# Graph max-aggregation layer with normalisation and a routed feed-forward block

A Trainium2 kernel in raw Bass, and a series of changes to it. Each change is traced through the code, then its result is given.

Every engine runs its own static stream; `positions()` gives ten stages of `NS` positions, so that a batch is normalised and prepared in stage s, aggregated in stage s + 1 and sent through the feed-forward layers in stage s + 2. For six of the eight row tiles the scalar and tensor engines turn the adjacency into `mask`, `at` and `rank`, the vector engine makes one-hot matrices from the ranks, and `fold_slot` and `merge` keep the running maximum that ends in `aggT`. For the two hub tiles the vector engine finds the first 25 neighbours, and gpsimd gathers their rows from the DRAM `table` by `idx`. `tile_again` holds a second path that computes a single tile from its adjacency. Counting semaphores, drains on the vector engine and small rings of buffers order all of this.

## The inputs

The reference program's inputs, by name, type and shape:

~~~text
x: float32 [8, 1024, 128]
adj: int32 [8, 1024, 1024]
L0_gnn_W: float32 [256, 128]
L0_gnn_b: float32 [128]
L0_ffn_route_id: int32 [64]
L0_ffn_Wi: float32 [256, 128]
L0_ffn_bi: float32 [256]
L0_ffn_Wr: float32 [2, 16, 256, 256]
L0_ffn_br: float32 [2, 16, 256]
L0_ffn_Ws: float32 [2, 1, 256, 256]
L0_ffn_bs: float32 [2, 1, 256]
L0_ffn_Wo: float32 [128, 256]
L0_ffn_bo: float32 [128]
~~~

## The kernel

This version passes the check below. Parts that the changes do not touch are left out, as marked.

~~~python
from contextlib import ExitStack
import concourse.bass as bass
from concourse import mybir
F32 = mybir.dt.float32
BF16 = mybir.dt.bfloat16
I32 = mybir.dt.int32
ALU = mybir.AluOpType
ACT = mybir.ActivationFunctionType
AX_X = mybir.AxisListType.X
P = 128
TOPK = 25
ROUNDS = 4
EPS = 1e-5
NEG_BIG = -3.0e38
HUBS = 2
SPLITS = 3
CHUNKS = 2
AHEAD = 3
RING = 4
HALF = 13
GROUPS = [(0, 1), (1, 1), (2, 2), (4, 2), (6, 2)]
CAPS = [[9, 8, 7, 7, 7, 7],
# ... lines 23 to 26 left out
def slot_order():
    def of(many):
        return [(g, r, sum(c >= r for c in CAPS[g])) for g in range(len(GROUPS)) if GROUPS[g][1] == many
                for r in range(1, CAPS[g][0] + 1)]
    two, one = of(2), of(1)
    order = two[:len(two) - len(one)]
    for a, b in zip(two[len(two) - len(one):], one):
        order += [a, b]
    return order
SLOTS = slot_order()
NS = len(SLOTS)
def gnn_ffn_program(nc, x, adj, gnn_W, gnn_b, route_id, Wi, bi, Wr, br, Ws, bs, Wo, bo, out):
    B, N, C = x.shape
    IT = N // P
    T = B * IT
    TT = IT - HUBS
    COLS = TT * P
    CW = COLS // CHUNKS
    HID = Wi.shape[0]
    HC = HID // P
    L, NE = Wr.shape[0], Wr.shape[1]
    E1 = NE + 1
    NB = L * NE + L + 1
    NG = len(GROUPS)
    BANK = 512
    SMALL = 7 + 2 * SPLITS
    TABROW = N + P
    WROW = HC * HID + HC
    ZROWS = 16
    ZEROS = -(-B * TABROW // (P * ZROWS))
    NW = L * E1
    CAP_RUNS = [(g, t, t + n, CAPS[g][t]) for g in range(NG) for t in range(TT)
                for n in [sum(c == CAPS[g][t] for c in CAPS[g][t:])] if t == 0 or CAPS[g][t] != CAPS[g][t - 1]]
    CONSTS = NG + 9
    assert HC == 2 and L == 2 and all(w == TT for _, _, w in SLOTS[0:2])
    ORDER = [2, 3, 4, 5, 6, 7, 0, 1]
    TR_AT = {3: 0, 4: 1, 5: 2, 6: 3, 7: 4, 8: 5}
    PICK_AT = {9: (0, 0), 10: (0, 1), 11: (1, 0), 12: (1, 1)}
    MOST_AT = {11: 0, 13: 1}
    RANK_AT = {14 + jt: jt for jt in range(IT)}
    TOP_AT = [9, 10, 11, 13, 14, 15, 16, 18, 19, 20, 21, 23, 24, 25, 26, 27]
    REDUCE_AT = {5: (0, 0), 12: (0, 1), 17: (1, 0), 22: (1, 1)}
    W_AT = {12: [(0, 0), (0, 1)], 13: [(1, 0), (1, 1)]}
    LAYER_AT = [{14 + i: i for i in range(IT)}, {22 + i: i for i in range(IT)}]
    OUT_AT = {30: 0, 31: 1}
    WEIGHTS_AT = [4 + m if m < 6 else NS + m - 6 for m in range(NW)]
# ... lines 73 to 77 left out
    table = nc.dram_tensor("feature_table", [B * TABROW, C], F32, kind="Internal").ap()
    table_b = table.rearrange("(b r) c -> b r c", b=B)
    folded = nc.dram_tensor("folded_weights", [L * E1, P, WROW], F32, kind="Internal").ap()
    wr_t = Wr.rearrange("l e (j p) d -> (l e) p j d", p=P)
    ws_t = Ws.rearrange("l s (j p) d -> (l s) p j d", p=P)
    with ExitStack() as ctx:
        def sb(name, shape, dt=F32):
            return ctx.enter_context(nc.sbuf_tensor(name, shape, dt))
        def pb(name, shape, dt=F32):
            return ctx.enter_context(nc.psum_tensor(name, shape, dt))
        def sem(name):
            return ctx.enter_context(nc.semaphore(name))
        ident = sb("ident", [P, P])
        identb = sb("identb", [P, P], BF16)
        before = sb("before", [P, P], BF16)
        onesb = sb("onesb", [P, P], BF16)
        pick = sb("pick", [P, IT, NG + 1], BF16)
        down = sb("down", [P, N])
        ranks = sb("ranks", [P, 32])
        base = sb("base", [P, B])
        lane = sb("lane", [P, 1])
        spread = sb("spread", [P, TOPK])
        caps = sb("caps", [NG + 1, B, TT])
        gw = sb("gw", [P, 2, C])
        bias_rows = sb("bias_rows", [SPLITS, 2, BANK // C, C], BF16)
        wiT = sb("wiT", [P, HID])
        woT = sb("woT", [P, HC, C])
        biasT = sb("biasT", [P, HC, NB])
        bias = sb("bias", [P, E1, L, HC])
        route_f = sb("route_f", [1, 2, T])
        route = sb("route", [1, T], I32)
# ... lines 109 to 115 left out
        newton = sb("newton", [P, 2, IT])
        xn = sb("xn", [P, 3, IT, C])
        rest = sb("rest", [P, IT, C])
        xsplit = sb("xsplit", [P, 2, SPLITS, IT, C], BF16)
        adj_sb = sb("adj_sb", [P, 4, N], I32)
        mask = sb("mask", [P, 2, N], BF16)
        at = sb("at", [P, IT, COLS], BF16)
        rank = sb("rank", [P, 2, IT, COLS], BF16)
        onehot = sb("onehot", [P, RING, 2, COLS], BF16)
        acc = sb("acc", [P, 2, COLS])
        aggT = sb("aggT", [P, COLS])
        most = sb("most", [NG + 1, B * TT])
        overb = sb("overb", [NG + 1, B * TT], BF16)
        over = sb("over", [1, B * TT], I32)
        over_any = sb("over_any", [1, 1], I32)
        score = sb("score", [P, HUBS, N])
        top = sb("top", [P, HUBS, 8 * ROUNDS])
        idx = sb("idx", [P, 2, HUBS, TOPK], I32)
        floor = sb("floor", [P, 2, HUBS])
        gath = sb("gath", [P, TOPK, C])
# ... lines 136 to 154 left out
        NIN = 4
        NST = 4
# ... lines 157 to 189 left out
        s_tr = sem("s_tr")
        s_at = sem("s_at")
        s_cnt = sem("s_cnt")
        s_most = sem("s_most")
        s_rank = sem("s_rank")
        s_q = sem("s_q")
        s_onehot = sem("s_onehot")
        s_slot = sem("s_slot")
        s_max = sem("s_max")
        s_agg = sem("s_agg")
        s_idx = sem("s_idx")
        s_gathA = sem("s_gathA")
        s_gathB = sem("s_gathB")
        s_redA = sem("s_redA")
        s_redB = sem("s_redB")
        s_hub = sem("s_hub")
        s_nT = sem("s_nT")
        s_nTc = sem("s_nTc")
        s_gnn = sem("s_gnn")
# ... lines 209 to 247 left out
        def positions():
            for s in range(B + 2):
                for p in range(NS):
                    yield s, p
        def weights_at(s, p, late):
            at_ = s * NS + p - late
            return [m for m in range(NW) if WEIGHTS_AT[m] == at_]
        def matrix(m):
            return (m, NE) if m < L else ((m - L) // NE, (m - L) % NE)
# ... lines 257 to 272 left out
        def _(sp):
            def load_x(b):
                sp.dma_start(xs[:, b % 3, :, :], x_t[b]).then_inc(s_x[b % 3], 16)
            def load_adj(b, q):
                sp.dma_start(adj_sb[:, q % 4, :], adj_t[b * IT + ORDER[q]]).then_inc(s_adj[q % 4], 16)
            def load_w(m):
                sp.dma_start(w_in[m % NIN], ws_t[m] if m < L else wr_t[m - L]).then_inc(s_wload[m % NIN], 16)
# ... lines 280 to 297 left out
            for s, p in positions():
# ... lines 299 to 310 left out
                if s < B:
                    if 3 <= p < 5:
                        sp.wait_ge(s_mask, s * TT + p - 2)
                        load_adj(s, p + 1)
                    if 5 <= p < 7:
                        sp.wait_ge(s_mask, s * TT + p - 2)
                        load_adj(s, p + 1)
                    if p == 11 and s + 1 < B:
                        sp.wait_ge(s_mask, s * TT + TT)
                        load_adj(s + 1, 0)
                        load_adj(s + 1, 1)
                        if s >= 2:
                            sp.wait_ge(s_var2, s - 1)
                        load_x(s + 1)
                        for h in range(HUBS):
                            sp.wait_ge(s_scored, s * HUBS + h + 1)
                            load_adj(s + 1, 2 + h)
                    if p == 13:
                        if s == 0:
                            sp.wait_ge(s_zero, 16 * ZEROS)
                        sp.wait_ge(s_xn, s + 1)
                        sp.dma_start(table_b[s, 0:N, :].rearrange("(t p) c -> p t c", p=P), xn[:, s % 3, :, :]
                                     ).then_inc(s_tab[s % 2], 16)
                for m in weights_at(s, p, 1):
                    if m + NIN < NW:
                        sp.wait_ge(s_wT, m + 1)
                        load_w(m + NIN)
                if 0 <= k < B:
                    if 15 <= p < 15 + IT:
# ... lines 340 to 351 left out
            def tile_again(t, b, one, dma):
                sp.dma_start(adj_sb[:, 0, :], adj_t[bass.ds(t, 1)].rearrange("a p n -> (a p) n")).then_inc(r_adj, 16)
                sp.dma_start(xs[:, 0, 0, :], x_rows[bass.ds(t, 1)].rearrange("a p c -> (a p) c")).then_inc(r_x, 16)
                e = sp.value_load(route[0:1, bass.ds(t, 1)], min_val=0, max_val=NE)
                for l in range(L):
                    sp.dma_start(wst[:, l, :], folded[bass.ds(e + l * E1, 1)].rearrange("a p w -> (a p) w")
                                 ).then_inc(r_w[l], 16)
                sp.wait_ge(s_const, CONSTS)
                sp.wait_ge(r_y, one)
                sp.dma_start(out_rows[bass.ds(t, 1)].rearrange("a p c -> (a p) c"), y[:, 0, :]).then_inc(r_stored, 16)
                sp.wait_ge(s_const, CONSTS)
                sp.wait_ge(r_stored, dma)
            again(sp, tile_again)
        @block.gpsimd
        def _(pool):
# ... lines 367 to 370 left out
            pool.affine_select(out=ident[:, :], in_=ident[:, :], compare_op=ALU.not_equal, fill=1.0,
                               base=0, pattern=[[-1, P]], channel_multiplier=1).then_inc(s_memset, 1)
            pool.affine_select(out=before[:, :], in_=onesb[:, :], compare_op=ALU.is_gt, fill=0.0,
                               base=0, pattern=[[1, P]], channel_multiplier=-1).then_inc(s_memset, 1)
            pool.wait_ge(s_memset, 5)
            pool.affine_select(out=before[:, :], in_=before[:, :], compare_op=ALU.not_equal, fill=256.0,
                               base=0, pattern=[[1, P]], channel_multiplier=-1).then_inc(s_const, 1)
            pool.tensor_copy(identb[:, :], ident[:, :]).then_inc(s_const, 1)
            for g, (first, many) in enumerate(GROUPS):
                pool.memset(pick[:, first:first + many, g:g + 1], 1.0).then_inc(s_const, 1)
            pool.memset(pick[:, :, NG:NG + 1], 1.0).then_inc(s_const, 1)
            pool.iota(down[:, :], [[-1, N]], N, channel_multiplier=0,
                      allow_small_or_imprecise_dtypes=True).then_inc(s_const, 1)
            pool.iota(ranks[:, :], [[1, 32]], 1, channel_multiplier=0,
                      allow_small_or_imprecise_dtypes=True).then_inc(s_const, 1)
            pool.iota(base[:, :], [[TABROW, B]], N, channel_multiplier=0,
                      allow_small_or_imprecise_dtypes=True).then_inc(s_const, 1)
            pool.iota(lane[:, :], [[1, 1]], 0, channel_multiplier=1,
                      allow_small_or_imprecise_dtypes=True).then_inc(s_const, 1)
            pool.memset(gath[:, 0:ZROWS, :], 0.0).then_inc(s_const, 1)
            pool.memset(caps[:, :, :], float(TOPK)).then_inc(s_const, 1)
            pool.wait_ge(s_const, CONSTS)
            for q in range(4):
                pool.wait_ge(s_adj[q], 16)
            for z in range(0, B * TABROW, P * ZROWS):
                rows = min(ZROWS, (B * TABROW - z) // P)
                pool.dma_start(table[z:z + P * rows].rearrange("(p t) c -> p t c", p=P), gath[:, 0:rows, :]
                               ).then_inc(s_zero, 16)
            for g, t0, t1, cap in CAP_RUNS:
                pool.affine_select(out=caps[:, :, t0:t1], in_=caps[:, :, t0:t1], compare_op=ALU.not_equal,
                                   fill=float(cap), base=-g, pattern=[[0, B], [0, t1 - t0]], channel_multiplier=1)
                pool.drain()
            pool.wait_ge(s_zero, 16 * ZEROS)
            def first_rest(b):
                pool.wait_ge(s_hi, b + 1)
                pool.tensor_tensor(rest[:, :, :], xn[:, b % 3, :, :], xsplit[:, b % 2, 0],
                                   ALU.subtract).then_inc(s_rest, 1)
            def second_rest(b):
                pool.wait_ge(s_mid, b + 1)
                pool.tensor_tensor(xsplit[:, b % 2, 2], rest[:, :, :], xsplit[:, b % 2, 1],
                                   ALU.subtract).then_inc(s_split, 1)
            def gather(b, h, entries, signal, reduced):
                pool.wait_ge(s_idx, b * HUBS + h + 1)
                if b + h > 0:
                    pool.wait_ge(reduced, b * HUBS + h)
                pool.wait_ge(s_tab[b % 2], 16 * (b // 2 + 1))
                for j in entries:
                    pool.indirect_dma_start(gath[:, j, :], None, table,
                                            bass.IndirectOffsetOnAxis(ap=idx[:, b % 2, h, j:j + 1], axis=0)
                                            ).then_inc(signal, 16)
# ... lines 421 to 429 left out
            def tile_again(t, b, one, dma):
                pool.wait_ge(s_const, CONSTS)
                pool.wait_ge(r_idx, one)
                for j in range(TOPK):
                    pool.indirect_dma_start(gath[:, j, :], None, table,
                                            bass.IndirectOffsetOnAxis(ap=idx[:, 0, 0, j:j + 1], axis=0)
                                            ).then_inc(r_gath, 16)
            again(pool, tile_again)
        @block.scalar
        def _(act):
            act.wait_ge(s_const, CONSTS)
            def normalise(to, source, t):
                return act.activation(to, source, ACT.Identity, bias=shift1[:, t], scale=rstd1[:, t])
            def finish(k, p):
                if p == 0:
                    for g in range(2):
                        act.wait_ge(s_nT, 3 * k + g + 1)
                        act.activation(xnT[:, 4 * g:4 * g + 4, :].rearrange("p t c -> p (t c)"),
                                       ffn_ps[1 - g][:, :], ACT.Copy).then_inc(s_nTc, 1)
                if p == 1:
                    act.wait_ge(s_nT, 3 * k + 3)
                    act.activation(hubT[:, :, :].rearrange("p t c -> p (t c)"), ffn_ps[1][:, 0:HUBS * C],
                                   ACT.Copy).then_inc(s_nTc, 1)
                if p == 7:
                    act.wait_ge(s_var2, k + 1)
                    act.activation(std2[:, :], mv2[:, :, 1], ACT.Sqrt).then_inc(s_std2, 1)
                if p in (8, 9):
                    g = p - 8
                    if k > 0:
                        act.wait_ge(s_out[g], 16 * k)
                    act.wait_ge(s_norm2, k + 1)
                    for i in range(4 * g, 4 * g + 4):
                        ins = act.activation(h0[:, i, :], x1[:, i, :], ACT.Identity, bias=shift2[:, i:i + 1],
                                             scale=r2[:, i:i + 1])
                    ins.then_inc(s_h0, 1)
                if p in (10, 11):
                    g = p - 10
                    act.wait_ge(s_h0T, 2 * k + g + 1)
                    act.activation(h0T[:, 4 * g:4 * g + 4, :].rearrange("p t c -> p (t c)"),
                                   ffn_ps[1 - g][:, :], ACT.Copy).then_inc(s_h0c, 1)
                for g, j in W_AT.get(p, []):
                    act.wait_ge(s_in, 4 * k + 2 * g + j + 1)
                    act.activation(hT[:, 0, j, 4 * g:4 * g + 4, :].rearrange("p t c -> p (t c)"),
                                   ffn_ps[1 - j][:, :], ACT.Relu, bias=biasT[:, j, NB - 1:NB]).then_inc(s_inr, 1)
                for l in range(L):
                    if p in LAYER_AT[l]:
                        i = LAYER_AT[l][p]
                        act.wait_ge(s_l[l], k * IT + i + 1)
                        for j in range(HC):
                            ins = act.activation(hT[:, 1 - l, j, i, :], ffn_ps[(i + 1) % 2][:, j * P:(j + 1) * P],
                                                 ACT.Relu, bias=wst[:, i, HC * HID + j:HC * HID + j + 1])
                        ins.then_inc(s_r[l], 1)
            def prepare(s, p):
                if p in TR_AT:
                    n = TR_AT[p]
                    act.wait_ge(s_tr, s * TT + n + 1)
                    act.activation(at[:, :, n * P:(n + 1) * P],
                                   prep_ps[n % 2][:, :].rearrange("p (j i) -> p j i", j=IT),
                                   ACT.Square).then_inc(s_at, 1)
                if p in RANK_AT:
                    jt = RANK_AT[p]
                    for c in range(CHUNKS):
                        act.wait_ge(s_rank, 2 * IT * s + 2 * jt + c + 1)
                        if jt == 0 and c == 0 and s >= 2:
                            act.wait_ge(s_agg, s - 1)
                        act.activation(rank[:, s % 2, jt, c * CW:(c + 1) * CW], prep_f[c][:, 0:CW],
                                       ACT.Copy, bias=-255.0).then_inc(s_q, 1)
                if p == 2:
                    act.wait_ge(s_var1, s + 1)
                    act.activation(std[:, :], mv[:, :, 1], ACT.Sqrt).then_inc(s_std1, 1)
                if 9 <= p < 13:
                    if p == 9:
                        act.wait_ge(s_norm1, s + 1)
                        if s >= 3:
                            act.wait_ge(s_rest, s - 2)
                            act.wait_ge(s_tab[(s - 3) % 2], 16 * ((s - 3) // 2 + 1))
                            act.wait_ge(s_nT, 3 * (s - 2))
                    for i in range(2 * (p - 9), 2 * (p - 9) + 2):
                        t = s * IT + i
                        ins = normalise(xn[:, s % 3, i, :], xs[:, s % 3, i, :], slice(t, t + 1))
                    if p == 12:
                        ins.then_inc(s_xn, 1)
                if p == 13:
                    act.wait_ge(s_xn, s + 1)
                    if s >= 2:
                        act.wait_ge(s_agg, s - 1)
                    act.activation(xsplit[:, s % 2, 0], xn[:, s % 3, :, :], ACT.Copy).then_inc(s_hi, 1)
                if p == 22:
                    act.wait_ge(s_rest, s + 1)
                    act.activation(xsplit[:, s % 2, 1], rest[:, :, :], ACT.Copy).then_inc(s_mid, 1)
            for s, p in positions():
                for m in weights_at(s, p, 2):
                    l, e = matrix(m)
                    act.wait_ge(s_wfold, m + 1)
                    act.dma_start(folded[l * E1 + e], wst[:, m % NST, :]).then_inc(s_wstore[m % NST], 16)
                if s < B and 2 <= p < 2 + TT:
                    n = p - 2
                    q = ORDER.index(n + HUBS)
                    act.wait_ge(s_adj[q % 4], 32 * s + 16 * (q // 4 + 1))
                    if n >= 2 or s > 0:
                        act.wait_ge(s_tr, s * TT + n - 1)
                    act.activation(mask[:, n % 2, :], adj_sb[:, q % 4, :], ACT.Sign).then_inc(s_mask, 1)
                if 2 <= s:
                    finish(s - 2, p)
                if s < B:
                    prepare(s, p)
            def tile_again(t, b, one, dma):
                one_tile = bass.ds(t, 1)
                act.wait_ge(s_const, CONSTS)
                act.wait_ge(r_x, dma)
                normalise(rest[:, 0, :], xs[:, 0, 0, :], one_tile).then_inc(r_xn, 1)
                act.wait_ge(s_const, CONSTS)
                act.wait_ge(r_T, one)
                act.activation(xnT[:, 0, :], ffn_ps[0][:, 0:C], ACT.Copy)
                act.activation(hubT[:, 0, :], ffn_ps[1][:, 0:C], ACT.Copy).then_inc(r_Tc, 1)
                act.wait_ge(s_const, CONSTS)
                act.wait_ge(r_var, one)
                act.activation(std2[:, 0:1], mv2[:, 0, 1:2], ACT.Sqrt).then_inc(r_std, 1)
                act.wait_ge(s_const, CONSTS)
                act.wait_ge(r_h0T, one)
                act.activation(h0T[:, 0, :], ffn_ps[1][:, 0:C], ACT.Copy).then_inc(r_h0c, 1)
                act.wait_ge(s_const, CONSTS)
                act.wait_ge(r_in, one)
                for j in range(HC):
                    ins = act.activation(hT[:, 0, j, 0, :], slot_ps[0][:, j * P:(j + 1) * P], ACT.Relu,
                                         bias=biasT[:, j, NB - 1:NB])
                ins.then_inc(r_inr, 1)
                for l in range(L):
                    act.wait_ge(s_const, CONSTS)
                    act.wait_ge(r_l[l], one)
                    for j in range(HC):
                        ins = act.activation(hT[:, 1 - l, j, 0, :], ffn_ps[l][:, j * P:(j + 1) * P], ACT.Relu,
                                             bias=wst[:, l, HC * HID + j:HC * HID + j + 1])
                    ins.then_inc(r_r[l], 1)
            again(act, tile_again)
        @block.tensor
        def _(pe):
            pe.wait_ge(s_const, CONSTS)
            def start_with_bias(bank, which):
                pe.matmul(bank, onesb[0:SPLITS, :], bias_rows[:, which].rearrange("p t c -> p (t c)"),
                          start=True, stop=False)
            def slot(b, p):
# ... lines 572 to 577 left out
                if n >= 2:
                    pe.wait_ge(s_max, n - 1)
                for j in range(many):
                    for part in range(SPLITS):
# ... lines 582 to 587 left out
            def finish(k, p):
# ... lines 589 to 599 left out
                if p == 1:
                    pe.wait_ge(s_nTc, 3 * k + 1)
                    pe.wait_ge(s_hub, HUBS * (k + 1))
                    for h in range(HUBS):
                        mm = pe.transpose(ffn_ps[1][:, h * P:(h + 1) * P], hub[:, h, :], ident[:, :])
                    mm.then_inc(s_nT, 1)
                if 2 <= p < 6:
                    g, first = (p - 2) // 2, 2 * (p - 2)
                    if p == 2:
                        pe.wait_ge(s_nTc, 3 * k + 3)
                        pe.wait_ge(s_agg, k + 1)
                    if p % 2 == 0:
                        start_with_bias(ffn_ps[g][:, :], 0)
                    for i in (first, first + 1):
                        o = ffn_ps[g][:, (i % 4) * P:(i % 4 + 1) * P]
                        a = hubT[:, i, :] if i < HUBS else aggT[:, (i - HUBS) * P:(i - HUBS + 1) * P]
                        pe.matmul(o, xnT[:, i, :], gw[:, 0, :], start=False, stop=False)
                        mm = pe.matmul(o, a, gw[:, 1, :], start=False, stop=(i % 4 == 3))
                    if p % 2 == 1:
                        mm.then_inc(s_gnn, 1)
                if p in (10, 11):
                    g = p - 10
                    pe.wait_ge(s_h0, 2 * k + g + 1)
                    for i in range(4):
                        mm = pe.transpose(ffn_ps[1 - g][:, i * P:(i + 1) * P], h0[:, 4 * g + i, :], ident[:, :])
                    mm.then_inc(s_h0T, 1)
                for g, j in W_AT.get(p, []):
# ... lines 627 to 630 left out
                    pe.matmul(ffn_ps[1 - j][:, :], wiT[:, j * P:(j + 1) * P],
                              h0T[:, 4 * g:4 * g + 4, :].rearrange("p t c -> p (t c)"),
                              start=True, stop=True).then_inc(s_in, 1)
                for l in range(L):
                    if p in LAYER_AT[l]:
# ... lines 636 to 659 left out
            def prepare(s, p):
                if p in TR_AT:
                    n = TR_AT[p]
                    pe.wait_ge(s_mask, s * TT + n + 1)
                    if n >= 2:
                        pe.wait_ge(s_at, s * TT + n - 1)
                    elif s > 0:
                        pe.wait_ge(s_q, 2 * IT * s)
                    for jt in range(IT):
                        mm = pe.transpose(prep_ps[n % 2][:, jt * P:(jt + 1) * P],
                                          mask[:, n % 2, jt * P:(jt + 1) * P], identb[:, :])
                    mm.then_inc(s_tr, 1)
                if p in PICK_AT:
                    c, part = PICK_AT[p]
                    pe.wait_ge(s_at, (s + 1) * TT)
                    for jt in range(part * IT // 2, (part + 1) * IT // 2):
                        mm = pe.matmul(prep_f[c][0:NG + 1, 0:CW], pick[:, jt, :], at[:, jt, c * CW:(c + 1) * CW],
                                       start=(jt == 0), stop=(jt == IT - 1))
                    if part == 1:
                        mm.then_inc(s_cnt, 1)
                if p in RANK_AT:
                    jt = RANK_AT[p]
                    second = [f for f, many in GROUPS if many == 2 and f + 1 == jt]
                    for c in range(CHUNKS):
                        if jt == 0:
                            pe.wait_ge(s_most, CHUNKS * s + c + 1)
                        else:
                            pe.wait_ge(s_q, 2 * IT * s + 2 * jt + c - 1)
                        cols = slice(c * CW, (c + 1) * CW)
                        mm = pe.matmul(prep_f[c][:, 0:CW], before[:, :], at[:, jt, cols],
                                       start=True, stop=not second)
                        if second:
                            mm = pe.matmul(prep_f[c][:, 0:CW], onesb[:, :], at[:, jt - 1, cols],
                                           start=False, stop=True)
                        mm.then_inc(s_rank, 1)
# ... lines 695 to 724 left out
            def tile_again(t, b, one, dma):
# ... lines 726 to 745 left out
                for l in range(L):
# ... lines 747 to 754 left out
                    mm.then_inc(r_l[l], 1)
                pe.wait_ge(s_const, CONSTS)
                pe.wait_ge(r_r[L - 1], one)
                start_with_bias(slot_ps[1][:, 0:BANK], 1)
# ... lines 759 to 764 left out
        def _(dve):
            def step(ins):
                dve.drain()
            dve.wait_ge(s_const, CONSTS)
            def newton_rstd(out_r, v, sd, tmp):
                r, e = tmp[:, 0, :], tmp[:, 1, :]
                step(dve.reciprocal(r, sd))
                step(dve.tensor_tensor(e, r, r, ALU.mult))
                step(dve.tensor_tensor(e, e, v, ALU.mult))
                step(dve.tensor_scalar(e, e, -0.5, 1.5, ALU.mult, ALU.add))
                step(dve.tensor_tensor(out_r, r, e, ALU.mult))
            def one_hot(n):
                b, p = divmod(n, NS)
                g, r, wide = SLOTS[p]
                first, many = GROUPS[g]
                if r == 1:
                    dve.wait_ge(s_q, 2 * IT * b + 2 * (first + many))
                dve.tensor_scalar(onehot[:, n % RING, 0:many, 0:wide * P],
                                  rank[:, b % 2, first:first + many, 0:wide * P], ranks[:, r - 1:r], None,
                                  ALU.is_equal).then_inc(s_onehot, 1)
            def fold_slot(b, p):
                n = b * NS + p
                cols = SLOTS[p][2] * P
                dve.wait_ge(s_slot, n + 1)
                if p < 2:
                    dve.tensor_scalar(acc[:, p, :], slot_ps[n % 2][:, 0:cols], 0.0, None, ALU.max).then_inc(s_max, 1)
                else:
                    dve.tensor_tensor(acc[:, p % 2, 0:cols], slot_ps[n % 2][:, 0:cols], acc[:, p % 2, 0:cols],
                                      ALU.max).then_inc(s_max, 1)
            def merge(b):
                dve.drain()
                if b > 0:
                    dve.wait_ge(s_gnn, 2 * b)
                dve.tensor_tensor(aggT[:, :], acc[:, 0, :], acc[:, 1, :], ALU.max).then_inc(s_agg, 1)
                dve.drain()
            def prepare(s, p):
                own = slice(s * IT, (s + 1) * IT)
                if p in (0, 1):
                    if p == 0:
                        dve.wait_ge(s_x[s % 3], 16 * (s // 3 + 1))
                    for i in range(4 * p, 4 * p + 4):
                        dve.bn_stats(stats[:, i, :], xs[:, s % 3, i, :])
                if p == 2:
                    dve.drain()
                    for i in range(IT):
                        dve.bn_aggr(mv[:, i, :], stats[:, i, :])
                    dve.drain()
                    dve.tensor_scalar(mv[:, :, 1], mv[:, :, 1], EPS, None, ALU.add).then_inc(s_var1, 1)
                if p == 3:
                    dve.wait_ge(s_std1, s + 1)
                    newton_rstd(rstd1[:, own], mv[:, :, 1], std[:, :], newton)
                    dve.scalar_tensor_tensor(out=shift1[:, own], in0=mv[:, :, 0], scalar=-1.0, in1=rstd1[:, own],
                                             op0=ALU.mult, op1=ALU.mult).then_inc(s_norm1, 1)
                if p in MOST_AT:
                    c = MOST_AT[p]
                    dve.wait_ge(s_cnt, CHUNKS * s + c + 1)
                    t0 = s * TT + c * TT // CHUNKS
                    dve.tensor_reduce(most[:, t0:t0 + TT // CHUNKS],
                                      prep_f[c][0:NG + 1, 0:CW].rearrange("p (t i) -> p t i", i=P),
                                      AX_X, ALU.max).then_inc(s_most, 1)
                if p in TOP_AT:
                    top_piece(s, TOP_AT.index(p))
            def top_piece(s, n):
                h = n % HUBS
                if n < HUBS:
                    q = ORDER.index(h)
                    dve.wait_ge(s_adj[q % 4], 32 * s + 16 * (q // 4 + 1))
                    dve.scalar_tensor_tensor(out=score[:, h, :], in0=adj_sb[:, q % 4, :], scalar=0.0,
                                             in1=down[:, :], op0=ALU.not_equal,
                                             op1=ALU.mult).then_inc(s_scored, 1)
                    return
                r, what = divmod(n // HUBS - 1, 2)
                dve.drain()
                if what == 0:
                    dve.max(top[:, h, 8 * r:8 * r + 8], score[:, h, :])
                else:
                    dve.match_replace(score[:, h, :], top[:, h, 8 * r:8 * r + 8], score[:, h, :], 0.0)
                if what == 0 and r == ROUNDS - 1:
                    dve.drain()
                    if s >= 2:
                        dve.wait_ge(s_hub, HUBS * (s - 1))
                    dve.tensor_scalar(floor[:, s % 2, h:h + 1], top[:, h, TOPK:TOPK + 1], 0.0, NEG_BIG,
                                      ALU.is_gt, ALU.mult)
                    dve.tensor_scalar(spread[:, :], top[:, h, 0:TOPK], 0.0, lane[:, 0:1], ALU.is_equal, ALU.mult)
                    dve.drain()
                    dve.scalar_tensor_tensor(out=idx[:, s % 2, h, :], in0=spread[:, :], scalar=base[:, s:s + 1],
                                             in1=top[:, h, 0:TOPK], op0=ALU.add, op1=ALU.subtract
                                             ).then_inc(s_idx, 1)
            def larger(to, a, c):
                ins = dve.tensor_tensor(to, a, c, ALU.max)
                dve.drain()
                return ins
            def reduce_half(b, h, part):
                n = b * HUBS + h + 1
                if part == 0:
                    dve.wait_ge(s_gathA, 16 * HALF * n)
                    larger(gath[:, 0:6, :], gath[:, 0:6, :], gath[:, 6:12, :])
                    larger(gath[:, 0:3, :], gath[:, 0:3, :], gath[:, 3:6, :])
                    larger(gath[:, 0, :], gath[:, 0, :], gath[:, 1, :])
                    larger(gath[:, 0, :], gath[:, 0, :], gath[:, 2, :])
                    larger(half_max[:, :], gath[:, 0, :], gath[:, 12, :]).then_inc(s_redA, 1)
                else:
                    dve.wait_ge(s_gathB, 16 * (TOPK - HALF) * n)
                    larger(gath[:, 13:19, :], gath[:, 13:19, :], gath[:, 19:25, :])
                    larger(gath[:, 13:16, :], gath[:, 13:16, :], gath[:, 16:19, :])
                    larger(gath[:, 13, :], gath[:, 13, :], gath[:, 14, :])
                    larger(gath[:, 13, :], gath[:, 13, :], gath[:, 15, :])
                    larger(half_max[:, :], gath[:, 13, :], half_max[:, :]).then_inc(s_redB, 1)
                    if b > 0:
                        dve.wait_ge(s_nT, 3 * b)
                    dve.tensor_scalar(hub[:, h, :], half_max[:, :], floor[:, b % 2, h:h + 1], None,
                                      ALU.max).then_inc(s_hub, 1)
            def split_biases():
                part = [bias_rows[:, :, p, :] for p in range(2)]
# ... lines 879 to 893 left out
            def fold_weights(m):
# ... lines 895 to 928 left out
                else:
                    dve.tensor_tensor(o, ffn_ps[m % 2][:, :], wsI[:, l, :], ALU.add).then_inc(s_wfold, 1)
            def finish(k, p):
                if p in (4, 6):
                    g = (p - 4) // 2
                    dve.wait_ge(s_gnn, 2 * k + g + 1)
                    dve.scalar_tensor_tensor(out=x1[:, 4 * g:4 * g + 4, :].rearrange("p t c -> p (t c)"),
                                             in0=ffn_ps[g][:, :], scalar=0.0,
                                             in1=xs[:, k % 3, 4 * g:4 * g + 4, :].rearrange("p t c -> p (t c)"),
                                             op0=ALU.max, op1=ALU.add)
                    dve.drain()
                    for i in range(4 * g, 4 * g + 4):
                        dve.bn_stats(st2[:, i, :], x1[:, i, :])
                if p == 7:
                    dve.drain()
                    for i in range(IT):
                        dve.bn_aggr(mv2[:, i, :], st2[:, i, :])
                    dve.drain()
                    dve.tensor_scalar(mv2[:, :, 1], mv2[:, :, 1], EPS, None, ALU.add).then_inc(s_var2, 1)
                if p == 8:
                    dve.wait_ge(s_std2, k + 1)
                    newton_rstd(r2[:, :], mv2[:, :, 1], std2[:, :], newton)
                    dve.scalar_tensor_tensor(out=shift2[:, :], in0=mv2[:, :, 0], scalar=-1.0, in1=r2[:, :],
                                             op0=ALU.mult, op1=ALU.mult).then_inc(s_norm2, 1)
                if p in (31, 32):
                    g = p - 31
                    dve.wait_ge(s_o, 2 * k + g + 1)
                    dve.tensor_tensor(y[:, 4 * g:4 * g + 4, :].rearrange("p t c -> p (t c)"), ffn_ps[1 - g][:, :],
                                      x1[:, 4 * g:4 * g + 4, :].rearrange("p t c -> p (t c)"),
                                      ALU.add).then_inc(s_y, 1)
            for s, p in positions():
                if 1 <= s <= B:
                    fold_slot(s - 1, p)
                ahead = (s - 1) * NS + p + AHEAD
                if 0 <= ahead < B * NS:
                    one_hot(ahead)
                if 1 <= s <= B and p == NS - 1:
                    merge(s - 1)
                if 2 <= s:
                    finish(s - 2, p)
                if s < B:
                    prepare(s, p)
                if 1 <= s <= B and p in REDUCE_AT:
                    reduce_half(s - 1, *REDUCE_AT[p])
                for m in weights_at(s, p, 1):
                    fold_weights(m)
                if (s, p) == (B, 0):
# ... lines 976 to 980 left out
            step(dve.tensor_reduce(most[0:1, 0:1], prep_f[0][0:1, 0:B * TT], AX_X, ALU.max))
            dve.tensor_scalar(over_any[:, :], most[0:1, 0:1], 0.5, None, ALU.is_gt).then_inc(s_over, 1)
            gathered = dve.alloc_register("gathered")
            dve.reg_mov(gathered, 0)
            def tile_again(t, b, one, dma):
                dve.reg_add(gathered, gathered, 16 * TOPK)
                dve.wait_ge(s_const, CONSTS)
                dve.wait_ge(r_adj, dma)
                step(dve.scalar_tensor_tensor(out=score[:, 0, :], in0=adj_sb[:, 0, :], scalar=0.0, in1=down[:, :],
# ... lines 990 to 995 left out
                step(dve.tensor_scalar(idx[:, 0, 0, :], top[:, 0, 0:TOPK], -1.0, base[:, bass.ds(b, 1)],
                                       ALU.mult, ALU.add).then_inc(r_idx, 1))
                dve.wait_ge(s_const, CONSTS)
                dve.wait_ge(r_gath, gathered)
                step(dve.tensor_reduce(half_max[:, :], gath[:, :, :].rearrange("p k c -> p c k"), AX_X, ALU.max))
                step(dve.tensor_scalar(hub[:, 0, :], half_max[:, :], floor[:, 0, 0:1], None, ALU.max
                                       ).then_inc(r_hub, 1))
                dve.wait_ge(s_const, CONSTS)
                dve.wait_ge(r_gnn, one)
                step(dve.scalar_tensor_tensor(out=x1[:, 0, :], in0=ffn_ps[0][:, 0:C], scalar=0.0,
# ... lines 1006 to 1018 left out
_INS = ['x', 'adj', 'L0_gnn_W', 'L0_gnn_b', 'L0_ffn_route_id', 'L0_ffn_Wi', 'L0_ffn_bi', 'L0_ffn_Wr', 'L0_ffn_br',
        'L0_ffn_Ws', 'L0_ffn_bs', 'L0_ffn_Wo', 'L0_ffn_bo']
_OUTS = [((8, 1024, 128), 'float32')]
def kernel(**inputs):
# ... lines 1023 to 1028 left out
    for name in _INS:
        a = _np.ascontiguousarray(inputs[name])
        arrays[f"in_{name}_dram"] = a
        args.append(nc.dram_tensor(f"in_{name}_dram", a.shape, _mybir.dt.from_np(a.dtype), kind="ExternalInput").ap())
    for i, (shape, dtype) in enumerate(_OUTS):
        dt = _mybir.dt.from_np(_np.dtype(dtype))
        args.append(nc.dram_tensor(f"out_{i}_dram", shape, dt, kind="ExternalOutput").ap())
# ... lines 1036 to 1040 left out
~~~

## The check

Each version is built for the chip and then run in the instruction-level simulator with its race detector on. The run must end, and the outputs must be finite and agree with the reference within bounds. A version can fail by a data race (a PSUM bank conflict among them), a semaphore race, a deadlock, NaN or inf, wrong values, a read of memory that it has not written, or a refusal by the build. The simulator fills memory that was never written with NaN and refuses most reads of bytes that still belong to an earlier tile.

## Change 1, to the kernel above

This one passes the check and is taken as given; a later change starts from it.

~~~diff
--- before.py
+++ after.py
@@ -845,11 +845,9 @@
                         dve.wait_ge(s_hub, HUBS * (s - 1))
                     dve.tensor_scalar(floor[:, s % 2, h:h + 1], top[:, h, TOPK:TOPK + 1], 0.0, NEG_BIG,
                                       ALU.is_gt, ALU.mult)
-                    dve.tensor_scalar(spread[:, :], top[:, h, 0:TOPK], 0.0, lane[:, 0:1], ALU.is_equal, ALU.mult)
                     dve.drain()
-                    dve.scalar_tensor_tensor(out=idx[:, s % 2, h, :], in0=spread[:, :], scalar=base[:, s:s + 1],
-                                             in1=top[:, h, 0:TOPK], op0=ALU.add, op1=ALU.subtract
-                                             ).then_inc(s_idx, 1)
+                    dve.tensor_scalar(idx[:, s % 2, h, :], top[:, h, 0:TOPK], -1.0, base[:, s:s + 1],
+                                      ALU.mult, ALU.add).then_inc(s_idx, 1)
             def larger(to, a, c):
                 ins = dve.tensor_tensor(to, a, c, ALU.max)
                 dve.drain()
~~~

## Change 2, to the kernel above

~~~diff
--- before.py
+++ after.py
@@ -122,8 +122,7 @@
         at = sb("at", [P, IT, COLS], BF16)
         rank = sb("rank", [P, 2, IT, COLS], BF16)
         onehot = sb("onehot", [P, RING, 2, COLS], BF16)
-        acc = sb("acc", [P, 2, COLS])
-        aggT = sb("aggT", [P, COLS])
+        aggT = sb("aggT", [P, 2, COLS])
         most = sb("most", [NG + 1, B * TT])
         overb = sb("overb", [NG + 1, B * TT], BF16)
         over = sb("over", [1, B * TT], I32)
@@ -196,7 +195,6 @@
         s_onehot = sem("s_onehot")
         s_slot = sem("s_slot")
         s_max = sem("s_max")
-        s_agg = sem("s_agg")
         s_idx = sem("s_idx")
         s_gathA = sem("s_gathA")
         s_gathB = sem("s_gathB")
@@ -491,7 +489,7 @@
                     for c in range(CHUNKS):
                         act.wait_ge(s_rank, 2 * IT * s + 2 * jt + c + 1)
                         if jt == 0 and c == 0 and s >= 2:
-                            act.wait_ge(s_agg, s - 1)
+                            act.wait_ge(s_max, (s - 1) * NS)
                         act.activation(rank[:, s % 2, jt, c * CW:(c + 1) * CW], prep_f[c][:, 0:CW],
                                        ACT.Copy, bias=-255.0).then_inc(s_q, 1)
                 if p == 2:
@@ -512,7 +510,7 @@
                 if p == 13:
                     act.wait_ge(s_xn, s + 1)
                     if s >= 2:
-                        act.wait_ge(s_agg, s - 1)
+                        act.wait_ge(s_max, (s - 1) * NS)
                     act.activation(xsplit[:, s % 2, 0], xn[:, s % 3, :, :], ACT.Copy).then_inc(s_hi, 1)
                 if p == 22:
                     act.wait_ge(s_rest, s + 1)
@@ -607,12 +605,12 @@
                     g, first = (p - 2) // 2, 2 * (p - 2)
                     if p == 2:
                         pe.wait_ge(s_nTc, 3 * k + 3)
-                        pe.wait_ge(s_agg, k + 1)
+                        pe.wait_ge(s_max, (k + 1) * NS)
                     if p % 2 == 0:
                         start_with_bias(ffn_ps[g][:, :], 0)
                     for i in (first, first + 1):
                         o = ffn_ps[g][:, (i % 4) * P:(i % 4 + 1) * P]
-                        a = hubT[:, i, :] if i < HUBS else aggT[:, (i - HUBS) * P:(i - HUBS + 1) * P]
+                        a = hubT[:, i, :] if i < HUBS else aggT[:, k % 2, (i - HUBS) * P:(i - HUBS + 1) * P]
                         pe.matmul(o, xnT[:, i, :], gw[:, 0, :], start=False, stop=False)
                         mm = pe.matmul(o, a, gw[:, 1, :], start=False, stop=(i % 4 == 3))
                     if p % 2 == 1:
@@ -786,17 +784,14 @@
                 n = b * NS + p
                 cols = SLOTS[p][2] * P
                 dve.wait_ge(s_slot, n + 1)
-                if p < 2:
-                    dve.tensor_scalar(acc[:, p, :], slot_ps[n % 2][:, 0:cols], 0.0, None, ALU.max).then_inc(s_max, 1)
+                if p == 0:
+                    if b >= 2:
+                        dve.wait_ge(s_gnn, 2 * (b - 1))
+                    ins = dve.tensor_scalar(aggT[:, b % 2, :], slot_ps[n % 2][:, 0:cols], 0.0, None, ALU.max)
                 else:
-                    dve.tensor_tensor(acc[:, p % 2, 0:cols], slot_ps[n % 2][:, 0:cols], acc[:, p % 2, 0:cols],
-                                      ALU.max).then_inc(s_max, 1)
-            def merge(b):
-                dve.drain()
-                if b > 0:
-                    dve.wait_ge(s_gnn, 2 * b)
-                dve.tensor_tensor(aggT[:, :], acc[:, 0, :], acc[:, 1, :], ALU.max).then_inc(s_agg, 1)
-                dve.drain()
+                    ins = dve.tensor_tensor(aggT[:, b % 2, 0:cols], slot_ps[n % 2][:, 0:cols],
+                                            aggT[:, b % 2, 0:cols], ALU.max)
+                ins.then_inc(s_max, 1)
             def prepare(s, p):
                 own = slice(s * IT, (s + 1) * IT)
                 if p in (0, 1):
@@ -962,8 +957,6 @@
                 ahead = (s - 1) * NS + p + AHEAD
                 if 0 <= ahead < B * NS:
                     one_hot(ahead)
-                if 1 <= s <= B and p == NS - 1:
-                    merge(s - 1)
                 if 2 <= s:
                     finish(s - 2, p)
                 if s < B:
~~~

The change replaces the two `acc` accumulators and `merge` with one running maximum in a double-buffered `aggT`, and replaces `s_agg` waits with `s_max` waits. Two things are to be checked: whether the `s_gnn` wait in `fold_slot` keeps `aggT[:, b % 2]` unwritten until its earlier readers finish, and whether each `fold_slot` sees the completed `aggT` write of the one before it.

The earlier readers of `aggT[:, b % 2]` are the folds of batch b - 2, which the tensor engine awaits through `s_max` in `finish(b - 2)`, and the matmuls of `finish(b - 2)` behind that wait. `finish` raises `s_gnn` at positions 3 and 5, twice a batch, on the last matmul issued there. The Trainium skill's TensorE page says that matmuls complete in program order. `dve.wait_ge(s_gnn, 2 * (b - 1))` therefore covers every read by batches 0 to b - 2, and this place holds.

`fold_slot(0, 0)` writes 768 columns of `aggT[:, 0]`, and `fold_slot(0, 1)` reads the same columns. Between them the vector engine issues `one_hot(3)` and four `bn_stats`, with no drain. The second fold waits for `s_slot` at 2, but the tensor engine's `if n >= 2:` and `pe.wait_ge(s_max, n - 1)` tie slot n to the folds up to n - 2, and slot 1 to no fold.

The two halves of `acc` put each read two folds behind its write; now it is one. The skill's VectorE page says the pipeline DRAIN does not make such a read safe. In its measurement one intervening op removed the stale read, but here no wait or drain orders the pair, which breaks the check's rule: a data race on `aggT`.

Verdict: it fails with a data race.

Result: the version failed with a data race.

~~~text
RaceCondition: Single-core race (core 0)
READ(aggT) without proper synchronization with prior op WRITE(aggT) which is DVE instruction #96, but this READ is only synchronized with DVE instructions through #94.
Prior Instruction I-10952 : DVE TensorScalarPtr wait:S[s_slot]>=1 out=[dt.float32@aggT_set:[[1536, 128], [1, 768]]] in=[dt.float32@slot_ps0_set:[[1024, 128], [1, 768]], 0] op0=AluOpType.max reverse0=False op1=AluOpType.bypass reverse1=False apply_transpose=False is_tensor_scalar_addr=False is_scalar_tensor_tensor=False is_tensor_tensor_scan=False negate_second_output=False  update:S[s_max]++1
[cut]
~~~

## Change 3, on top of change 1

This one passes the check and is taken as given; a later change starts from it.

~~~diff
--- before.py
+++ after.py
@@ -50,14 +50,12 @@
     NG = len(GROUPS)
     BANK = 512
     SMALL = 7 + 2 * SPLITS
-    TABROW = N + P
+    TABROW = N + 1
     WROW = HC * HID + HC
-    ZROWS = 16
-    ZEROS = -(-B * TABROW // (P * ZROWS))
     NW = L * E1
     CAP_RUNS = [(g, t, t + n, CAPS[g][t]) for g in range(NG) for t in range(TT)
                 for n in [sum(c == CAPS[g][t] for c in CAPS[g][t:])] if t == 0 or CAPS[g][t] != CAPS[g][t - 1]]
-    CONSTS = NG + 9
+    CONSTS = NG + 8
     assert HC == 2 and L == 2 and all(w == TT for _, _, w in SLOTS[0:2])
     ORDER = [2, 3, 4, 5, 6, 7, 0, 1]
     TR_AT = {3: 0, 4: 1, 5: 2, 6: 3, 7: 4, 8: 5}
@@ -95,8 +93,6 @@
         down = sb("down", [P, N])
         ranks = sb("ranks", [P, 32])
         base = sb("base", [P, B])
-        lane = sb("lane", [P, 1])
-        spread = sb("spread", [P, TOPK])
         caps = sb("caps", [NG + 1, B, TT])
         gw = sb("gw", [P, 2, C])
         bias_rows = sb("bias_rows", [SPLITS, 2, BANK // C, C], BF16)
@@ -326,8 +322,6 @@
                             sp.wait_ge(s_scored, s * HUBS + h + 1)
                             load_adj(s + 1, 2 + h)
                     if p == 13:
-                        if s == 0:
-                            sp.wait_ge(s_zero, 16 * ZEROS)
                         sp.wait_ge(s_xn, s + 1)
                         sp.dma_start(table_b[s, 0:N, :].rearrange("(t p) c -> p t c", p=P), xn[:, s % 3, :, :]
                                      ).then_inc(s_tab[s % 2], 16)
@@ -385,22 +379,15 @@
                       allow_small_or_imprecise_dtypes=True).then_inc(s_const, 1)
             pool.iota(base[:, :], [[TABROW, B]], N, channel_multiplier=0,
                       allow_small_or_imprecise_dtypes=True).then_inc(s_const, 1)
-            pool.iota(lane[:, :], [[1, 1]], 0, channel_multiplier=1,
-                      allow_small_or_imprecise_dtypes=True).then_inc(s_const, 1)
-            pool.memset(gath[:, 0:ZROWS, :], 0.0).then_inc(s_const, 1)
+            pool.memset(gath[:, 0, :], 0.0).then_inc(s_const, 1)
             pool.memset(caps[:, :, :], float(TOPK)).then_inc(s_const, 1)
             pool.wait_ge(s_const, CONSTS)
-            for q in range(4):
-                pool.wait_ge(s_adj[q], 16)
-            for z in range(0, B * TABROW, P * ZROWS):
-                rows = min(ZROWS, (B * TABROW - z) // P)
-                pool.dma_start(table[z:z + P * rows].rearrange("(p t) c -> p t c", p=P), gath[:, 0:rows, :]
-                               ).then_inc(s_zero, 16)
+            pool.dma_start(table_b[:, N, :], gath[0:B, 0, :]).then_inc(s_zero, 16)
             for g, t0, t1, cap in CAP_RUNS:
                 pool.affine_select(out=caps[:, :, t0:t1], in_=caps[:, :, t0:t1], compare_op=ALU.not_equal,
                                    fill=float(cap), base=-g, pattern=[[0, B], [0, t1 - t0]], channel_multiplier=1)
                 pool.drain()
-            pool.wait_ge(s_zero, 16 * ZEROS)
+            pool.wait_ge(s_zero, 16)
             def first_rest(b):
                 pool.wait_ge(s_hi, b + 1)
                 pool.tensor_tensor(rest[:, :, :], xn[:, b % 3, :, :], xsplit[:, b % 2, 0],
@@ -514,7 +501,7 @@
                     if s >= 2:
                         act.wait_ge(s_agg, s - 1)
                     act.activation(xsplit[:, s % 2, 0], xn[:, s % 3, :, :], ACT.Copy).then_inc(s_hi, 1)
-                if p == 22:
+                if p == 18:
                     act.wait_ge(s_rest, s + 1)
                     act.activation(xsplit[:, s % 2, 1], rest[:, :, :], ACT.Copy).then_inc(s_mid, 1)
             for s, p in positions():
~~~

## Change 4, on top of change 3

~~~diff
--- before.py
+++ after.py
@@ -52,6 +52,8 @@
     SMALL = 7 + 2 * SPLITS
     TABROW = N + 1
     WROW = HC * HID + HC
+    ZROWS = 16
+    ZEROS = B * N // (P * ZROWS) + 1
     NW = L * E1
     CAP_RUNS = [(g, t, t + n, CAPS[g][t]) for g in range(NG) for t in range(TT)
                 for n in [sum(c == CAPS[g][t] for c in CAPS[g][t:])] if t == 0 or CAPS[g][t] != CAPS[g][t - 1]]
@@ -322,6 +324,8 @@
                             sp.wait_ge(s_scored, s * HUBS + h + 1)
                             load_adj(s + 1, 2 + h)
                     if p == 13:
+                        if s == 0:
+                            sp.wait_ge(s_zero, 16 * ZEROS)
                         sp.wait_ge(s_xn, s + 1)
                         sp.dma_start(table_b[s, 0:N, :].rearrange("(t p) c -> p t c", p=P), xn[:, s % 3, :, :]
                                      ).then_inc(s_tab[s % 2], 16)
@@ -379,10 +383,15 @@
                       allow_small_or_imprecise_dtypes=True).then_inc(s_const, 1)
             pool.iota(base[:, :], [[TABROW, B]], N, channel_multiplier=0,
                       allow_small_or_imprecise_dtypes=True).then_inc(s_const, 1)
-            pool.memset(gath[:, 0, :], 0.0).then_inc(s_const, 1)
+            pool.memset(gath[:, 0:ZROWS, :], 0.0).then_inc(s_const, 1)
             pool.memset(caps[:, :, :], float(TOPK)).then_inc(s_const, 1)
             pool.wait_ge(s_const, CONSTS)
-            pool.dma_start(table_b[:, N, :], gath[0:B, 0, :]).then_inc(s_zero, 16)
+            for q in range(4):
+                pool.wait_ge(s_adj[q], 16)
+            for z in range(0, B * N, P * ZROWS):
+                pool.dma_start(table[z:z + P * ZROWS].rearrange("(p t) c -> p t c", p=P), gath[:, 0:ZROWS, :]
+                               ).then_inc(s_zero, 16)
+            pool.dma_start(table[B * N:B * TABROW], gath[0:B, 0, :]).then_inc(s_zero, 16)
             for g, t0, t1, cap in CAP_RUNS:
                 pool.affine_select(out=caps[:, :, t0:t1], in_=caps[:, :, t0:t1], compare_op=ALU.not_equal,
                                    fill=float(cap), base=-g, pattern=[[0, B], [0, t1 - t0]], channel_multiplier=1)
@@ -501,7 +510,7 @@
                     if s >= 2:
                         act.wait_ge(s_agg, s - 1)
                     act.activation(xsplit[:, s % 2, 0], xn[:, s % 3, :, :], ACT.Copy).then_inc(s_hi, 1)
-                if p == 18:
+                if p == 22:
                     act.wait_ge(s_rest, s + 1)
                     act.activation(xsplit[:, s % 2, 1], rest[:, :, :], ACT.Copy).then_inc(s_mid, 1)
             for s, p in positions():
~~~

The change zeroes the whole `table` with `ZEROS` DMAs from `gath`, makes the first feature store wait for them, and moves the second `xsplit` copy to position 22. Two things are to be checked: whether the DMAs cover all `B * TABROW` rows and raise `s_zero` to `16 * ZEROS`, and whether each zero write lands before feature rows or gathers touch the same bytes.

`TABROW` is 1025, so `table` has 8200 rows. The loop steps by 2048 from 0 to 8192 and issues four DMAs of 2048 rows. The fifth writes `table[B * N:B * TABROW]`, eight rows, from `gath[0:B, 0, :]`. Five increments of 16 make 80, and `ZEROS` = 8192 // 2048 + 1 = 5 asks for 80. The memset of `gath[:, 0:ZROWS, :]` is one of the 13 counts in `CONSTS`, awaited before the first DMA. Coverage and count agree.

The store of batch 0 waits for the full 80, so all five writes have landed, and later stores follow it on the same stream. Pool keeps `pool.wait_ge(s_zero, 16)`, which does not ask for the full 80. `gather`, however, also waits for `s_tab[b % 2]`, raised by stores issued only after 80 was seen. So no gather reads `table` or overwrites `gath` early. `first_rest`, `second_rest` and the `caps` selects touch neither buffer. The copy at position 22 still sits between `s_rest` and `s_mid`, where the printed kernel has it.

Verdict: it passes the check.

Result: the version passed the check.

## Change 5, to the kernel above

~~~diff
--- before.py
+++ after.py
@@ -57,7 +57,7 @@
     NW = L * E1
     CAP_RUNS = [(g, t, t + n, CAPS[g][t]) for g in range(NG) for t in range(TT)
                 for n in [sum(c == CAPS[g][t] for c in CAPS[g][t:])] if t == 0 or CAPS[g][t] != CAPS[g][t - 1]]
-    CONSTS = NG + 9
+    CONSTS = NG + 8
     assert HC == 2 and L == 2 and all(w == TT for _, _, w in SLOTS[0:2])
     ORDER = [2, 3, 4, 5, 6, 7, 0, 1]
     TR_AT = {3: 0, 4: 1, 5: 2, 6: 3, 7: 4, 8: 5}
~~~

The change lowers `CONSTS`, the count that all engines await on `s_const`, from `NG + 9` to `NG + 8`, leaving the setup instructions as they were. Two things are to be checked: whether `gath` is fully zeroed before the zeroing DMAs read it, and whether an `s_const` wait for `CONSTS` implies that every setup write, `caps` included, has completed before its first use.

Pool's setup raises `s_const` 14 times, in this order: `before`, `identb`, five group memsets of `pick`, its last column, `down`, `ranks`, `base`, `lane`, `gath`, `caps`. The Trainium skill's GPSIMD page says that each core takes the next instruction after its share of the last, and that an instruction completes when all eight cores are done. Count 13 therefore means the first 13 writes, and the 13th is the memset of `gath[:, 0:ZROWS, :]`. The zeroing DMAs read zeroed bytes.

The memset of `caps` is the 14th, and `pool.wait_ge(s_const, CONSTS)` now passes at 13. The `s_adj` waits and the zeroing DMAs that follow do not wait for it either. The first `CAP_RUNS` entry, group 0, columns 0:1, then issues `pool.affine_select` with `caps[:, :, t0:t1]` as input and output, and `pool.drain()` comes only after it. The read of `caps` has no completed increment behind it: a data race. The stale read that the GPSIMD page describes is between different cores, and the six partitions of `caps` fit in the 16 of one core, but the check's rule is broken all the same.

Verdict: it fails with a data race.

Result: the version failed with a data race.

~~~text
RaceCondition: Single-core race (core 0)
READ(caps) without proper synchronization with prior op WRITE(caps) which is Pool instruction #24, but this READ is only synchronized with Pool instructions through #23.
Prior Instruction I-2479 :  PL Memset out=[dt.float32@caps_set:[[48, 6], [1, 48]]] mode=Const constant=1103626240  update:S[s_const]++1
Current Instruction I-2490 :  PL TensorScalarAffineSelect out=[dt.float32@caps_set:[[48, 6], [6, 8]]] in=[R[Pool_val_1091567616_2491], dt.float32@caps_set:[[48, 6], [6, 8]]] base=0 pattern=[[0, 8], [0, 1]] channel_multiplier=1 compare_op=AluOpType.not_equal fill_value=nan 
  Fi
~~~
